# A change to a kernel

A Trainium2 kernel in raw Bass. Each change is traced through the code before it is run; then its result is given, and at the end why.

## The inputs

From the reference program:

~~~python
kernel_name = 'mk_decoder_preln_d2_seqx_r4_7cac3d'
~~~

The reference program's inputs, by name, type and shape:

~~~text
x: float32 [2, 1024, 256]
ctx_1024: float32 [2, 77, 256]
fside_BxSxS2_0: float32 [2, 1024, 77]
L0_attn_in_proj_w: float32 [1024, 256]
L0_attn_conv_w: float32 [512, 1, 4]
L0_attn_conv_b: float32 [512]
L0_attn_x_proj_w: float32 [48, 512]
L0_attn_dt_proj_w: float32 [512, 16]
L0_attn_dt_proj_b: float32 [512]
L0_attn_A_log: float32 [512, 16]
L0_attn_D: float32 [512]
L0_attn_out_proj_w: float32 [256, 512]
L0_xattn_Wq: float32 [256, 256]
L0_xattn_bq: float32 [256]
L0_xattn_Wk: float32 [256, 256]
L0_xattn_bk: float32 [256]
L0_xattn_Wv: float32 [256, 256]
L0_xattn_bv: float32 [256]
L0_xattn_Wo: float32 [256, 256]
L0_xattn_bo: float32 [256]
L0_xattn_distance_scaling: float32 []
L0_ffn_wg: float32 [256, 8]
L0_ffn_w1: float32 [8, 256, 1024]
L0_ffn_w2: float32 [8, 1024, 256]
L1_attn_ln1_g: float32 [256]
L1_attn_ln1_b: float32 [256]
L1_attn_ln2_g: float32 [256]
L1_attn_ln2_b: float32 [256]
L1_attn_ln3_g: float32 [256]
L1_attn_ln3_b: float32 [256]
L1_attn_w_pot: float32 [256, 2]
L1_attn_b_pot: float32 [2]
L1_attn_w_bk: float32 [2, 256]
L1_attn_b_bk: float32 [256]
L1_attn_w_qkv: float32 [256, 1536]
L1_attn_b_qkv: float32 [1536]
L1_attn_w_out: float32 [512, 256]
L1_attn_b_out: float32 [256]
L1_attn_w_ff1: float32 [256, 1024]
L1_attn_b_ff1: float32 [1024]
L1_attn_w_ff2: float32 [1024, 256]
L1_attn_b_ff2: float32 [256]
L1_xattn_Wq: float32 [256, 256]
L1_xattn_bq: float32 [256]
L1_xattn_Wk: float32 [256, 256]
L1_xattn_bk: float32 [256]
L1_xattn_Wv: float32 [256, 256]
L1_xattn_bv: float32 [256]
L1_xattn_Wo: float32 [256, 256]
L1_xattn_bo: float32 [256]
L1_ffn_gate_w: float32 [8, 256]
L1_ffn_w1: float32 [8, 1024, 256]
L1_ffn_w2: float32 [8, 256, 1024]
L1_ffn_w3: float32 [8, 1024, 256]
~~~

## The kernel

This version passes the check below. Parts that the changes do not touch are left out, as marked.

~~~python
from contextlib import ExitStack
import concourse.bass as bass
from concourse import mybir
from concourse.bass import ds
ALU = mybir.AluOpType
ACT = mybir.ActivationFunctionType
F32 = mybir.dt.float32
BF16 = mybir.dt.bfloat16
U32 = mybir.dt.uint32
AX_X = mybir.AxisListType.X
P = 128
B, S, D = 2, 1024, 256
T = B * S
NT = T // P
# ... lines 15 to 39 left out
class LayerNorm:
# ... lines 41 to 65 left out
    def act(self, act):
# ... lines 67 to 70 left out
        for t in range(NT):
            act.wait_ge(self.tp_ready, t + 1)
            bank = self.banks[t % len(self.banks)]
            if self.gain is None:
                act.activation(self.dstT[:, :, t * P:(t + 1) * P],
                               bank[:, 0:D].rearrange("p (k n) -> p k n", k=KD), ACT.Copy).then_inc(self.xt_ready, 1)
            else:
                for k in range(KD):
                    ins = act.activation(self.dstT[:, k, t * P:(t + 1) * P], bank[:, k * P:(k + 1) * P], ACT.Identity,
                                         bias=self.bias[:, k:k + 1], scale=self.gain[:, k:k + 1])
# ... lines 81 to 111 left out
    g.ps = ctx.enter_context(nc.psum_tensor("ps", [P, 8, 512], F32))
    g.PS = [g.ps[:, i, :] for i in range(8)]
# ... lines 114 to 134 left out
HB = S // 512
RING = 3
def mamba(g, a):
    nc = g.nc
    PS = g.PS
    with ExitStack() as ctx:
# ... lines 141 to 179 left out
        y_ready, y_used, gy_ready = sem("y_ready"), sem("y_used"), sem("gy_ready")
        o_ready, o_used = sem("o_ready"), sem("o_used")
# ... lines 182 to 188 left out
        with nc.Block() as block:
# ... lines 190 to 194 left out
            def _(pool):
# ... lines 196 to 202 left out
                with pool.Fori(0, B) as b:
                    for blk in range(NBLK):
                        for it in range(ITS):
                            n, c = it // CPB, CPB * blk + it % CPB
                            step = blk * ITS + it
                            if it == 0:
                                pool.wait_ge(dtx_ready, (b + 1) * CI * HB)
# ... lines 210 to 216 left out
            def _(pe):
# ... lines 218 to 220 left out
                with pe.Fori(0, B) as b:
# ... lines 222 to 224 left out
                    for f in range(2 * CI):
                        for h in range(HB):
# ... lines 227 to 233 left out
                    for h in range(HB):
# ... lines 235 to 240 left out
                    for h in range(HB):
# ... lines 242 to 251 left out
                    def broadcast(blk, n):
                        m = blk * NS + n
                        for w in range(2):
                            for h in range(HB):
# ... lines 256 to 262 left out
                    for blk in range(NBLK):
                        if blk == 0:
                            broadcast(0, 0)
                        for it in range(ITS):
# ... lines 267 to 270 left out
                            if it < CPB:
# ... lines 272 to 274 left out
                                else:
                                    pe.wait_ge(y_used, b * (NBLK * 4) + 4 * blk)
                            pe.wait_ge(hc_ready, b * (NBLK * ITS) + step + 1)
                            for h in range(HB):
# ... lines 279 to 281 left out
                    for t in range(TB):
                        if t == 0:
                            pe.wait_ge(gy_ready, (b + 1) * CI * HB)
# ... lines 285 to 289 left out
                        ins.then_inc(o_ready, 1)
            @block.scalar
            def _(act):
# ... lines 293 to 298 left out
                with act.Fori(0, B) as b:
# ... lines 300 to 303 left out
                    for f in range(2 * CI):
                        for h in range(HB):
                            act.wait_ge(in_ready, b * 16 + k + 1)
                            if f < CI:
                                dst, fn = XC[:, f, DC - 1 + h * 512:DC - 1 + (h + 1) * 512], ACT.Copy
# ... lines 309 to 312 left out
                    for h in range(HB):
# ... lines 314 to 317 left out
                    for h in range(HB):
                        act.wait_ge(xp_ready, b * 2 + h + 1)
                        act.activation(XP[0:112, h * 512:(h + 1) * 512], PS[4 + h][0:112, :], ACT.Copy).then_inc(xp_used, 1)
                    ch.enter(b, 8)
                    for k in range(CI * HB):
# ... lines 323 to 328 left out
                        ch(act.activation(V(1, k), V(0, k), ACT.Exp, scale=-1.0))
                        act.activation(V(2, k), V(1, k), ACT.Ln, bias=1.0).then_inc(log_ready, 1)
                    for blk in range(NBLK):
                        def copy_bc(n):
                            m = blk * NS + n
                            for w in range(2):
                                for h in range(HB):
# ... lines 336 to 339 left out
                                    act.activation(BC[:, w, n % 2, h * 512:(h + 1) * 512], PS[4 + 2 * w + h][:, :],
                                                   ACT.Copy).then_inc(bc_copied, 1)
                        for it in range(ITS):
# ... lines 343 to 350 left out
                            act.activation(dA[:, step % RING, :], DT[:, c, :], ACT.Exp,
                                           scale=nA[:, c, n:n + 1]).then_inc(da_ready, 1)
                ch.leave(B)
            @block.vector
            def _(dve):
# ... lines 356 to 359 left out
                with dve.Fori(0, B) as b:
                    dve.wait_ge(o_ready, b * TB)
                    ch.enter(b, HB * CI * 3 + HB * 5 + HB * CI * 5)
                    for h in range(HB):
# ... lines 364 to 374 left out
                    for h in range(HB):
# ... lines 376 to 388 left out
                    for k in range(CI * HB):
# ... lines 390 to 403 left out
                    for blk in range(NBLK):
# ... lines 405 to 419 left out
                        for c in range(CPB):
                            for h in range(HB):
                                cc_, s = CPB * blk + c, slice(h * 512, (h + 1) * 512)
                                dve.scalar_tensor_tensor(GY[:, cc_, s], XS[:, cc_, s], skip[:, cc_:cc_ + 1],
                                                         PS[2 * c + h][:, :], ALU.mult, ALU.add).then_inc(y_used, 1)
                                dve.wait_ge(y_used, b * 8 + 4 * blk + 2 * c + h + 1)
                                dve.tensor_tensor(GY[:, cc_, s], GY[:, cc_, s], Z[:, cc_, s], ALU.mult).then_inc(gy_ready, 1)
                    for t in range(TB):
                        dve.wait_ge(o_ready, b * TB + t + 1)
# ... lines 429 to 438 left out
def attention(g, a, pre, sparse):
    nc = g.nc
    ps, PS = g.ps, g.PS
    with ExitStack() as ctx:
# ... lines 443 to 481 left out
        bo_added = sem("bo_added")
        k_ready, kt_ready, kbd_ready = sem("k_ready"), sem("kt_ready"), sem("kbd_ready")
# ... lines 484 to 488 left out
        tpa_ready, pta_ready, ot_ready, otc_ready, o_ready, x_ready = (
            sem("tpa_ready"), sem("pta_ready"), sem("ot_ready"), sem("otc_ready"), sem("o_ready"), sem("x_ready"))
# ... lines 491 to 499 left out
        with nc.Block() as block:
# ... lines 501 to 524 left out
            def _(pool):
# ... lines 526 to 540 left out
                with pool.Fori(0, NT) as i:
                    pool.wait_ge(ln.xn_ready, i + 1)
                    row = g.X[:, ds(i, 1), :].rearrange("p a d -> p (a d)")
                    pool.tensor_tensor(row, row, bo[:, :], ALU.add).then_inc(bo_added, 1)
# ... lines 545 to 552 left out
            def _(pe):
# ... lines 554 to 566 left out
                pe.wait_ge(kt_ready, KD)
# ... lines 568 to 641 left out
                for i in range(NT + 2):
                    if not sparse:
                        round_(i + 2)
                    elif i >= 2:
                        if i >= 3:
                            pe.wait_ge(x_ready, i - 2)
                        project(i - 2).then_inc(o_ready, 1)
# ... lines 649 to 653 left out
            def _(act):
                act.wait_ge(loaded, ALL)
                ch = Chain(act, act_chain)
                if not sparse:
# ... lines 658 to 661 left out
                    act.activation(LB[:, :, :], LB[:, :, :], ACT.Copy, scale=scaling[:, 1:2]).then_inc(lb_ready, 1)
                act.activation(bq[:, :], bq[:, :], ACT.Copy, scale=HD ** -0.5).then_inc(bq_scaled, 1)
                for k in range(KD):
                    act.wait_ge(k_ready, k + 1)
                    act.activation(KT[:, k, :], PS[4 + k][:, 0:B * SK], ACT.Identity, bias=bk[:, k:k + 1]).then_inc(kt_ready, 1)
# ... lines 667 to 669 left out
                for j in range(T // 512):
                    for f in range(KD):
                        act.wait_ge(q_ready, k + 1)
                        act.activation(QT[:, f, j * 512:(j + 1) * 512], PS[4 + k % 2][:, :], ACT.Identity,
                                       bias=bq[:, f:f + 1], scale=HD ** -0.5).then_inc(q_used, 1)
                        k += 1
                def out_steps(i, u):
                    fn = ACT.Relu if sparse else ACT.Copy
# ... lines 678 to 684 left out
                if sparse:
                    with act.Fori(0, NT // 2) as j:
                        for u in range(2):
                            act.wait_ge(sc_ready, 2 * j + u + 1)
                            act.activation(SC[:, ds(2 * j + u, 1), :, :].rearrange("p a (q h) s -> p (a q) (h s)", q=4),
                                           score_view(4 * u), ACT.Copy).then_inc(sc_copied, 1)
# ... lines 691 to 693 left out
                def outputs(i, u):
                    act.wait_ge(ot_ready, i + 1)
                    act.activation(OT[:, u, :], PS[7][:, 0:D], ACT.Copy).then_inc(otc_ready, 1)
# ... lines 697 to 711 left out
            def _(dve):
# ... lines 713 to 719 left out
                for h in range(2):
                    for b in range(B):
                        dve.wait_ge(kt_ready, h + 1)
# ... lines 723 to 777 left out
                dve.wait_ge(bo_added, NT)
                if sparse:
# ... lines 780 to 783 left out
                    def output(i):
                        dve.wait_ge(o_ready, i + 1)
# ... lines 786 to 895 left out
def ffn0(g, a):
    nc, PS = g.nc, g.PS
    with ExitStack() as ctx:
# ... lines 899 to 923 left out
        with nc.Block() as block:
# ... lines 925 to 1006 left out
            def _(act):
# ... lines 1008 to 1010 left out
                for e in range(E):
                    for s in range(CB):
                        act.wait_ge(dtp_ready, CB * e + s + 1)
                        act.activation(DIT[:, e % 2, :, s * P:(s + 1) * P], PS[s][:, 0:D].rearrange("p (k n) -> p k n", k=KD),
                                       ACT.Copy).then_inc(dit_ready, 1)
                    for s in range(CB):
# ... lines 1017 to 1019 left out
                        act.activation(EO[:, e % 2, s, :], PS[5 + s][:, 0:D], ACT.Copy).then_inc(eo_copied, 1)
# ... lines 1021 to 1055 left out
def ffn1(g, a):
    nc, PS = g.nc, g.PS
    I32 = mybir.dt.int32
    with ExitStack() as ctx:
# ... lines 1060 to 1096 left out
        with nc.Block() as block:
# ... lines 1098 to 1207 left out
            def _(act):
# ... lines 1209 to 1212 left out
                def rows(k):
                    act.wait_ge(dtp_ready, k + 1)
                    act.activation(DIT[:, k % 2, :, :], PS[6][:, 0:D].rearrange("p (k n) -> p k n", k=KD), ACT.Copy).then_inc(dit_ready, 1)
                rows(0)
                for k in range(MB + 1):
# ... lines 1218 to 1222 left out
                    if k >= 1:
                        for hf in range(2):
                            act.wait_ge(htp_ready, 2 * (k - 1) + hf + 1)
                            act.activation(HT[:, (k - 1) % 2, 4 * hf:4 * hf + 4, :], PS[4][:, :].rearrange("p (c n) -> p c n", c=4),
                                           ACT.Copy).then_inc(ht_ready, 1)
# ... lines 1228 to 1230 left out
                        act.activation(EO[:, (k - 1) % 2, :], PS[7 if k % 2 else 5][:, 0:D], ACT.Copy).then_inc(eo_copied, 1)
# ... lines 1232 to 1314 left out
ETA, DT_STEP, FLOOR = 0.1, 0.01, 0.1
# ... lines 1316 to 1326 left out
def resolvent(g, a, Hrow, XN, gamma):
    nc, PS = g.nc, g.PS
    with ExitStack() as ctx:
# ... lines 1330 to 1365 left out
        with nc.Block() as block:
# ... lines 1367 to 1416 left out
            def _(act):
# ... lines 1418 to 1424 left out
                for q, t in enumerate((sp, sg)):
                    act.wait_ge(abs_in, q + 1)
                    ch(act.activation(t[:, 1, :], t[:, 0, :], ACT.Abs))
                    ch(act.activation(t[:, 2, :], t[:, 1, :], ACT.Exp, scale=-1.0))
# ... lines 1429 to 1533 left out
def hebbian(g, a, Hrow, XN, gamma):
    nc, PS, ps = g.nc, g.PS, g.ps
    NP = PAIRS
    with ExitStack() as ctx:
# ... lines 1538 to 1546 left out
        ks, dec = sb("ks", [P, NT]), sb("dec", [P, NT])
# ... lines 1548 to 1550 left out
        KS = sb("KS", [P, 2, NP * P])
        QS = sb("QS", [P, 2, NP, P])
        PTm = sb("PTm", [P, 2, 2 * NP, P])
        HB = sb("HB", [P, 2, NP, P])
        WS = sb("WS", [P, NP, P])
        KVm = sb("KVm", [P, NP, P])
        ln = LayerNorm(g, ctx, "h_ln", Hrow, XN, g.XT, PS[0:4], g2, b2)
        loaded, chain, act_chain, consts = sem("loaded"), sem("chain"), sem("act_chain"), sem("consts")
        lc_ready, lc_copied, lb_ready, lb_used, dm_in, dm_out, eb_ready = (
            sem(n) for n in ("lc_ready", "lc_copied", "lb_ready", "lb_used", "dm_in", "dm_out", "eb_ready"))
        bo_added, ws_clear = sem("bo_added"), sem("ws_clear")
        qk_ready, qk_used, v_ready, vv_ready, vp_ready = (sem(n) for n in ("qk_ready", "qk_used", "v_ready", "vv_ready", "vp_ready"))
        kt_ready, ks_ready, s_ready, pt_ready, qs_ready = (sem(n) for n in ("kt_ready", "ks_ready", "s_ready", "pt_ready", "qs_ready"))
        o_ready, hb_ready, kv_ready, ws_ready, y_ready, y_used = (
            sem(n) for n in ("o_ready", "hb_ready", "kv_ready", "ws_ready", "y_ready", "y_used"))
        names = [(g2[:, :], "h_g2"), (b2[:, :], "h_b2"), (w_qkv[:, :, :], "h_w_qkv"), (w_out[:, :, :], "h_w_out"),
                 (b_qk[:, :], "h_b_qk"), (b_v[:, :], "h_b_v"), (b_out[:, :], "h_b_out")]
        ALL = 16 * len(names)
        GT = 4
        with nc.Block() as block:
            @block.sync
            def _(s):
                for dst, name in names:
                    src = a[name]
                    if src.shape[0] == 1:
                        src = src.to_broadcast([P, src.shape[1]])
                    s.dma_start(dst, src).then_inc(loaded, 16)
            @block.gpsimd
            def _(pool):
                pool.memset(blockd[:, :], 0.0).then_inc(consts, 1)
                pool.memset(VP[:, :, :, :], 0.0).then_inc(consts, 1)
                pool.wait_ge(consts, 2)
                pool.memset(blockd[0:HDW, 0:HDW], 1.0).then_inc(consts, 1)
                pool.wait_ge(consts, 3)
                pool.memset(blockd[HDW:P, HDW:P], 1.0).then_inc(consts, 1)
                pool.wait_ge(consts, 4)
                pool.wait_ge(loaded, ALL)
                for t in range(NT):
                    pool.wait_ge(ln.xn_ready, t + 1)
                    pool.tensor_tensor(Hrow[:, t, :], Hrow[:, t, :], b_out[:, :], ALU.add).then_inc(bo_added, 1)
                for t in range(NT):
                    r = t % 2
                    pool.wait_ge(vv_ready, t + 1)
                    if t >= 2:
                        pool.wait_ge(o_ready, t - 1)
                    v = VV[:, r, :].rearrange("p (q h e) -> p q h e", h=2, e=HDW)
                    vp = VP[:, r, :, :].rearrange("p (q h) e -> p q h e", h=2)
                    pool.tensor_copy(vp[:, :, 0, 0:HDW], v[:, :, 0, :]).then_inc(vp_ready, 1)
                    pool.tensor_copy(vp[:, :, 1, HDW:P], v[:, :, 1, :]).then_inc(vp_ready, 1)
                    pool.wait_ge(qk_used, 8 * (t // GT + 1))
                    pool.wait_ge(eb_ready, 4)
                    tt = t % GT
                    pool.tensor_tensor(QS[:, r, :, :], QK[:, (t // GT) % 2, 0:NP, tt * P:(tt + 1) * P],
                                       EB[:, t:t + 1, :].to_broadcast([P, NP, P]), ALU.mult).then_inc(qs_ready, 1)
            @block.tensor
            def _(pe):
                ln.pe(pe)
                pe.matmul(PS[4][:, 0:NT], g.upper[:, :], gamma[:, :], start=True, stop=True).then_inc(lc_ready, 1)
                pe.matmul(PS[5][:, 0:NT], g.ones[:, :], gamma[:, :], start=True, stop=True).then_inc(lc_ready, 1)
                for j in range(4):
                    if j >= 2:
                        pe.wait_ge(lb_used, j - 1)
                    for c in range(4):
                        t = 4 * j + c
                        ins = pe.matmul(PS[6 + j % 2][:, c * P:(c + 1) * P], gamma[:, t:t + 1].to_broadcast([P, P]), g.upper[:, :],
                                        start=True, stop=True)
                    ins.then_inc(lb_ready, 1)
                pe.wait_ge(loaded, ALL)
                def group(j):
                    pe.wait_ge(ln.xt_ready, GT * (j + 1) if j else NT)
                    for f in range(2 * NP):
                        n = 8 * j + f
                        if n >= 2:
                            pe.wait_ge(qk_used, n - 1)
                        for kd in range(KD):
                            ins = pe.matmul(PS[n % 2][:, :], w_qkv[:, kd, f * P:(f + 1) * P], g.XT[:, kd, j * 512:(j + 1) * 512],
                                            start=(kd == 0), stop=(kd == KD - 1))
                        ins.then_inc(qk_ready, 1)
                def tile_in(t):
                    r, tt = (t // GT) % 2, t % GT
                    if t >= 1:
                        pe.wait_ge(vv_ready, t)
                    for kd in range(KD):
                        ins = pe.matmul(PS[2][:, :], g.XT[:, kd, t * P:(t + 1) * P], w_qkv[:, kd, 2 * NP * P:3 * NP * P],
                                        start=(kd == 0), stop=(kd == KD - 1))
                    ins.then_inc(v_ready, 1)
# ... lines 1637 to 1642 stand in the diff
                    if t >= 1:
                        pe.wait_ge(pt_ready, t)
                    else:
                        pe.wait_ge(lc_copied, 2)
                    for h in range(2 * NP):
                        q, lo = h // 2, HDW * (h % 2)
                        ins = pe.matmul(PS[4 + h % 2][:, q * P:(q + 1) * P], QK[lo:lo + HDW, r, NP + q, tt * P:(tt + 1) * P],
                                        QK[lo:lo + HDW, r, q, tt * P:(tt + 1) * P], start=True, stop=True)
                    ins.then_inc(s_ready, 1)
                def tile_out(t):
                    r = t % 2
                    pe.wait_ge(pt_ready, t + 1)
                    pe.wait_ge(vp_ready, 2 * (t + 1))
                    pe.wait_ge(qs_ready, t + 1)
                    if t >= 1:
                        pe.wait_ge(hb_ready, t)
                        pe.wait_ge(ws_ready, t)
                    else:
                        pe.wait_ge(lb_used, 4)
                        pe.wait_ge(consts, 4)
                        pe.wait_ge(ws_clear, 1)
                    for q in range(NP):
                        out = PS[6][:, q * P:(q + 1) * P]
                        for h in range(2):
                            pe.matmul(out, VP[:, r, 2 * q + h, :], PTm[:, r, h * NP + q, :], start=(h == 0), stop=False)
                        ins = pe.matmul(out, WS[:, q, :], QS[:, r, q, :], start=False, stop=True)
                    ins.then_inc(o_ready, 1)
                    pe.wait_ge(ks_ready, t + 1)
                    for q in range(NP):
                        ins = pe.matmul(PS[7][:, q * P:(q + 1) * P], KS[:, r, q * P:(q + 1) * P], VV[:, r, q * P:(q + 1) * P],
# ... lines 1673 to 1688 stand in the diff
                act.wait_ge(loaded, ALL)
                ln.act(act)
                for q, (dst, bank) in enumerate(((Lc, 4), (Lt, 5))):
                    act.wait_ge(lc_ready, q + 1)
                    act.activation(dst[:, :], PS[bank][:, 0:NT], ACT.Copy).then_inc(lc_copied, 1)
                for j in range(4):
                    act.wait_ge(lb_ready, j + 1)
                    act.activation(EB[:, 4 * j:4 * j + 4, :], PS[6 + j % 2][:, :].rearrange("p (t n) -> p t n", n=P), ACT.Exp,
                                   scale=-DT_STEP).then_inc(eb_ready, 1)
                act.wait_ge(dm_in, 1)
# ... lines 1699 to 1718 stand in the diff
                ln.dve(dve)
                dve.wait_ge(lc_copied, 2)
                for j in range(4):
                    dve.wait_ge(eb_ready, j + 1)
                    for c in range(4):
                        t = 4 * j + c
                        ins = dve.tensor_scalar(DM[:, t, :], PS[6 + j % 2][:, c * P:(c + 1) * P], Lc[:, t:t + 1], 0.0,
                                                ALU.subtract, ALU.max)
                    ins.then_inc(lb_used, 1)
                dve.tensor_tensor(ks[:, :], Lt[:, :], Lc[:, :], ALU.subtract).then_inc(dm_in, 1)
                dve.wait_ge(dm_out, 1)
                ch.add(dve.tensor_scalar(ks[:, :], ks[:, :], ETA, None, ALU.mult))
                ch.add(dve.tensor_scalar(DM[:, :, :], DM[:, :, :], ETA, None, ALU.mult))
                ch.sync()
                ch(dve.tensor_tensor(DM[:, :, :], DM[:, :, :], g.upper[:, :].unsqueeze(1).to_broadcast([P, NT, P]), ALU.mult))
                dve.sem_inc(dm_out, 1)
                dve.memset(WS[:, :, :], 0.0).then_inc(ws_clear, 1)
# ... lines 1736 to 1742 stand in the diff
                        dve.wait_ge(kv_ready, t - 1)
                        dve.wait_ge(vp_ready, 2 * (t - 1))
                    dve.tensor_tensor(VV[:, r, :], PS[2][:, :], b_v[:, :], ALU.add).then_inc(vv_ready, 1)
                    dve.wait_ge(s_ready, t + 1)
                    if t >= 2:
# ... lines 1748 to 1753 stand in the diff
                        dve.memset(WS[:, :, :], 0.0).then_inc(ws_ready, 1)
                    else:
                        ch(dve.tensor_tensor(KVm[:, :, :], PS[7][:, :].rearrange("p (q n) -> p q n", n=P),
                                             blockd[:, :].unsqueeze(1).to_broadcast([P, NP, P]), ALU.mult))
# ... lines 1758 to 1765 stand in the diff
        sb = lambda n, s, dt=F32: ctx.enter_context(nc.sbuf_tensor("g_" + n, s, dt))
        sem = g.semaphores("g_")
        g3, b3 = sb("g3", [P, KD]), sb("b3", [P, KD])
        w1, w2 = sb("w1", [P, KD, F]), sb("w2", [P, FC, D])
        bf1, bf2 = sb("bf1", [P, FC]), sb("bf2", [P, D])
        GH = sb("GH", [P, 2, FC, 512])
        ln = LayerNorm(g, ctx, "g_ln", Hrow, XN, g.XT, PS[0:4], g3, b3)
        loaded, sums = sem("loaded"), sem("sums")
        h_ready, h_used, y_ready, y_used = sem("h_ready"), sem("h_used"), sem("y_ready"), sem("y_used")
        names = [(g3[:, :], "h_g3"), (b3[:, :], "h_b3"), (w1[:, :, :], "h_w_ff1"), (w2[:, :, :], "h_w_ff2"),
                 (bf1[:, :], "h_b_ff1"), (bf2[:, :], "h_b_ff2")]
        ALL = 16 * len(names)
        with nc.Block() as block:
            @block.sync
            def _(s):
                for dst, name in names:
                    src = a[name]
                    if src.shape[0] == 1:
                        src = src.to_broadcast([P, src.shape[1]])
                    s.dma_start(dst, src).then_inc(loaded, 16)
            @block.gpsimd
            def _(pool):
                pool.wait_ge(loaded, ALL)
                for t in range(NT):
                    pool.tensor_tensor(g.X[:, t, :], g.X[:, t, :], bf2[:, :], ALU.add).then_inc(sums, 1)
                for t in range(NT):
                    pool.wait_ge(sums, NT + t)
                    pool.tensor_tensor(g.X[:, t, :], g.X[:, t, :], Hrow[:, t, :], ALU.add).then_inc(sums, 1)
            @block.tensor
            def _(pe):
                ln.pe(pe)
                pe.wait_ge(loaded, ALL)
                def up(j):
                    pe.wait_ge(ln.xt_ready, 4 * (j + 1) if j else NT)
                    for f in range(FC):
                        n = FC * j + f
                        if n >= 4:
                            pe.wait_ge(h_used, n - 3)
                        for kd in range(KD):
                            ins = pe.matmul(PS[n % 4][:, :], w1[:, kd, f * P:(f + 1) * P], g.XT[:, kd, j * 512:(j + 1) * 512],
                                            start=(kd == 0), stop=(kd == KD - 1))
                        ins.then_inc(h_ready, 1)
                def down(j):
                    pe.wait_ge(h_used, FC * (j + 1))
                    for c in range(4):
                        t = 4 * j + c
                        if t >= 4:
                            pe.wait_ge(y_used, t - 3)
                        for f in range(FC):
                            ins = pe.matmul(PS[4 + t % 4][:, 0:D], GH[:, j % 2, f, c * P:(c + 1) * P], w2[:, f, :],
                                            start=(f == 0), stop=(f == FC - 1))
                        ins.then_inc(y_ready, 1)
                up(0)
                for j in range(4):
                    if j + 1 < 4:
                        up(j + 1)
                    down(j)
            @block.scalar
            def _(act):
                act.wait_ge(loaded, ALL)
                ln.act(act)
                for n in range(4 * FC):
                    j, f = n // FC, n % FC
                    act.wait_ge(h_ready, n + 1)
                    if j >= 2:
                        act.wait_ge(y_ready, 4 * (j - 1))
                    act.activation(GH[:, j % 2, f, :], PS[n % 4][:, :], ACT.Gelu_apprx_tanh, bias=bf1[:, f:f + 1]).then_inc(h_used, 1)
            @block.vector
            def _(dve):
                ln.dve(dve)
                dve.wait_ge(sums, 2 * NT)
                for t in range(NT):
                    dve.wait_ge(y_ready, t + 1)
                    dve.tensor_tensor(g.X[:, t, :], g.X[:, t, :], PS[4 + t % 4][:, 0:D], ALU.add).then_inc(y_used, 1)
STAGES = [mamba, xattn0, ffn0, mixer1, xattn1, ffn1]
def build(nc, a, out, which=range(6)):
    g = G(nc)
    with ExitStack() as ctx:
        setup(g, ctx, a)
        g.end_stage()
# ... lines 1846 to 1918 left out
~~~

## The check

Each version is built for the chip and then run in the instruction-level simulator with its race detector on. The run must end, and the outputs must be finite and agree with the reference within bounds. A version can fail by a data race, a semaphore race, a deadlock, NaN or inf, wrong values, a read of memory that it has not written, or a refusal by the build. The simulator fills memory that was never written with NaN and refuses most reads of bytes that still belong to an earlier tile.

## Change 1, to the kernel above

~~~diff
--- before.py
+++ after.py
@@ -1637,6 +1637,8 @@
                     pe.wait_ge(qk_used, 8 * (t // GT + 1))
                     if t >= 1:
                         pe.wait_ge(ks_ready, t)
+                    if t >= 2:
+                        pe.wait_ge(y_used, t - 1)
                     for q in range(NP):
                         ins = pe.transpose(PS[3][:, q * P:(q + 1) * P], QK[:, r, NP + q, tt * P:(tt + 1) * P], g.ident[:, :])
                     ins.then_inc(kt_ready, 1)
@@ -1673,16 +1675,19 @@
                                         start=True, stop=True)
                     ins.then_inc(kv_ready, 1)
                     pe.wait_ge(hb_ready, t + 1)
-                    pe.wait_ge(ks_ready, t + 1)
+                    pe.wait_ge(ks_ready, min(t + 2, NT))
+                    if t == NT - 1:
+                        pe.wait_ge(y_used, t)
                     for q in range(NP):
                         ins = pe.matmul(PS[3][:, 0:D], HB[:, r, q, :], w_out[:, q, :], start=(q == 0), stop=(q == NP - 1))
                     ins.then_inc(y_ready, 1)
-                    pe.wait_ge(y_used, t + 1)
-                for t in range(NT):
-                    if t % GT == 0:
+                for t in range(NT + 1):
+                    if t < NT and t % GT == 0:
                         group(t // GT)
-                    tile_in(t)
-                    tile_out(t)
+                    if t < NT:
+                        tile_in(t)
+                    if t >= 1:
+                        tile_out(t - 1)
             @block.scalar
             def _(act):
                 ch = Chain(act, act_chain)
@@ -1699,20 +1704,24 @@
                 act.activation(DM[:, :, :], DM[:, :, :], ACT.Exp, scale=-DT_STEP)
                 act.activation(ks[:, :], ks[:, :], ACT.Exp, scale=-DT_STEP)
                 act.activation(dec[:, :], Lt[:, :], ACT.Exp, scale=-DT_STEP).then_inc(dm_out, 1)
-                for t in range(NT):
-                    if t % GT == 0:
+                for t in range(NT + 1):
+                    if t < NT and t % GT == 0:
                         for f in range(2 * NP):
                             n = 8 * (t // GT) + f
                             act.wait_ge(qk_ready, n + 1)
                             act.activation(QK[:, (t // GT) % 2, f, :], PS[n % 2][:, :], ACT.Identity, bias=b_qk[:, f:f + 1]).then_inc(qk_used, 1)
-                    act.wait_ge(kt_ready, t + 1)
-                    if t == 0:
-                        act.wait_ge(dm_out, 2)
-                    if t >= 2:
-                        act.wait_ge(kv_ready, t - 1)
-                    act.activation(KS[:, t % 2, :], PS[3][:, :], ACT.Copy, scale=ks[:, t:t + 1]).then_inc(ks_ready, 1)
-                    act.wait_ge(o_ready, t + 1)
-                    act.activation(HB[:, t % 2, :, :], PS[6][:, :].rearrange("p (q n) -> p q n", n=P), ACT.Copy).then_inc(hb_ready, 1)
+                    if t < NT:
+                        act.wait_ge(kt_ready, t + 1)
+                        if t == 0:
+                            act.wait_ge(dm_out, 2)
+                        if t >= 2:
+                            act.wait_ge(kv_ready, t - 1)
+                        act.activation(KS[:, t % 2, :], PS[3][:, :], ACT.Copy, scale=ks[:, t:t + 1]).then_inc(ks_ready, 1)
+                    if t >= 1:
+                        act.wait_ge(o_ready, t)
+                        if t >= 3:
+                            act.wait_ge(y_ready, t - 2)
+                        act.activation(HB[:, (t - 1) % 2, :, :], PS[6][:, :].rearrange("p (q n) -> p q n", n=P), ACT.Copy).then_inc(hb_ready, 1)
             @block.vector
             def _(dve):
                 ch = Chain(dve, chain)
@@ -1736,7 +1745,7 @@
                 dve.wait_ge(consts, 4)
                 dve.wait_ge(ws_clear, 1)
                 dve.wait_ge(loaded, ALL)
-                for t in range(NT):
+                def tile_in(t):
                     r = t % 2
                     dve.wait_ge(v_ready, t + 1)
                     if t >= 2:
@@ -1748,6 +1757,7 @@
                         dve.wait_ge(o_ready, t - 1)
                     dve.tensor_tensor(PTm[:, r, :, :], ps[:, 4:6, :].rearrange("p b (h n) -> p (b h) n", n=P),
                                       DM[:, t:t + 1, :].to_broadcast([P, 2 * NP, P]), ALU.mult).then_inc(pt_ready, 1)
+                def tile_out(t):
                     dve.wait_ge(kv_ready, t + 1)
                     dve.wait_ge(o_ready, t + 1)
                     if t % TB == TB - 1:
@@ -1758,8 +1768,13 @@
                         dve.scalar_tensor_tensor(WS[:, :, :], WS[:, :, :], dec[:, t:t + 1], KVm[:, :, :], ALU.mult, ALU.add).then_inc(ws_ready, 1)
                     dve.wait_ge(ws_ready, t + 1)
                     dve.wait_ge(y_ready, t + 1)
-                    dve.wait_ge(bo_added, NT)
                     dve.tensor_tensor(Hrow[:, t, :], Hrow[:, t, :], PS[3][:, 0:D], ALU.add).then_inc(y_used, 1)
+                dve.wait_ge(bo_added, NT)
+                for t in range(NT + 1):
+                    if t < NT:
+                        tile_in(t)
+                    if t >= 1:
+                        tile_out(t - 1)
 def gelu_ffn(g, a, Hrow, XN):
     nc, PS = g.nc, g.PS
     with ExitStack() as ctx:
~~~

### Trace

1. Hunks, in order.
- PE `tile_in`: a new wait `y_used >= t - 1` for t >= 2, ahead of the transposes into PS[3].
- PE `tile_out`: the wait before the y matmul into PS[3] becomes `ks_ready >= min(t + 2, NT)`; at t = NT-1 there is also `y_used >= t`; the closing `y_used >= t + 1` goes.
- PE loop: NT + 1 trips, `tile_in(t)` then `tile_out(t - 1)`.
- ACT loop: the same skew, KS(t) then HB(t-1), with a new wait `y_ready >= t - 2` for t >= 3.
- DVE: the body is split into `tile_in` (VV, PTm) and `tile_out` (KVm, WS, Hrow); `bo_added` is waited once before the loop.
- Pool code is unchanged. NT is 16, GT is 4.

2. In the tile loop PS[3] has two uses: transposes of tile t (read by ACT as KS) and y of tile t (columns 0:D, read by DVE). The PE order is now T0, T1, y0, T2, y1, ..., T15, y14, y15.
- T1 waits `ks_ready >= 1`, so KS(0) has finished reading.
- y0 waits `ks_ready >= 2`, so KS(1) has read T1.
- T2 waits `ks_ready >= 2` and `y_used >= 1`: y0 has been consumed.
- Middle, t = 7: T7 follows y5 and waits `y_used >= 6`, which counts tiles 0..5. y6 follows T7 and waits `ks_ready >= 8`, which is KS(7).
- End: y14 waits `ks_ready >= 16`. y15 has no transpose before it, so it must wait for DVE's read of y14; `pe.wait_ge(y_used, t)` with t = 15 counts tiles 0..14.

Every switch of owner of the bank is ordered, so neither a data race nor a bank collision arises there.

3. Can the removed `pe.wait_ge(y_used, t + 1)` have protected something else? HB reuse did not depend on it: ACT's HB(t) could only follow y(t-1), because it waits for o(t), which PE issues behind y(t-1). HB(t-1) now writes slot (t-1)%2, last read by y of tile t-3. At trip 3, HB(2) writes slot 0 and waits `y_ready >= 1`, which is y0. At trip 16, HB(15) waits `y_ready >= 14`, whose last count is y13, slot 1. Trips 1 and 2 write fresh slots. The added wait names the reader directly; `o_ready >= t` already covers it, since PE issues o(t-1) behind y(t-3).

4. PS[6], PS[7] and WS.
- o(t) waits `hb_ready >= t`, so HB(t-1) has drained PS[6].
- o(0) waits `lb_used >= 4`, and DVE raises that only after `eb_ready`, so both early readers of PS[6] and PS[7] are done.
- kv(t) overwrites PS[7], read by the KVm product of tile t-1. `ws_ready >= t` stands at the head of `tile_out`, and the WS update consumes KVm; the `Chain` body is left out, but those adjacent lines are unchanged by the split.
- DVE writes WS(t) only after `o_ready >= t + 1`, and o(t+1) waits `ws_ready >= t + 1`. The recurrence and the memset at t%TB == TB-1 keep their tile order.

5. Double-buffered SBUF, now that `tile_in(t)` runs before `tile_out(t-1)`.
- KS(t) waits `kv_ready >= t - 1`, the reader of slot t-2. At trip 1, KS(1) takes slot 1 while kv0 still needs slot 0: disjoint.
- VV(t) waits `kv_ready >= t - 1` and `vp_ready >= 2 * (t - 1)`, both readers of tile t-2. At t = 2 these are kv0 and the two copies of tile 0.
- PTm(t) waits `o_ready >= t - 1`, which is o(t-2).
- VP(t) and QS(t) on Pool wait `o_ready >= t - 1`, the same reader.

A skew of one tile keeps two tiles live, and all four buffers have two slots.

6. QK slots turn over per group. Group 2 writes slot 0 at trip 8. The old PE readers (tiles 0..3) are transposes and scores of earlier trips, and the PSUM page of the Trainium skill says matmuls start and complete in program order, so `qk_ready` of group 2 covers them. Pool's QS(3) read slot 0; o(3) at PE trip 4 waited `qs_ready >= 4`, before group 2. ACT's wait on `qk_ready` thus inherits that order.

7. Scores and v. PS[2] is rewritten after `vv_ready >= t`; PS[4] and PS[5] after `pt_ready >= t`; S0 waits `lc_copied >= 2`. DVE `tile_in(1)` now runs before `tile_out(0)`, and its inputs v1 and s1 come from PE `tile_in(1)`, which needs only vv0, KS(0) and PTm(0).

8. Is there a cycle of waits? First trips:
- PE in(0), then in(1): needs `vv_ready >= 1` and `pt_ready >= 1` from DVE in(0), and `ks_ready >= 1` from ACT trip 0. ACT trip 0 needs only `qk_ready` of group 0, kt0 and `dm_out >= 2`, the last raised by DVE before its loop.
- PE out(0): o0 needs Pool tile 0 (VV0, qk_used 8, EB) and pt0. kv0 needs ks 1. y0 needs hb 1 and ks 2. ACT trip 1 performs KS(1) from kt1, which PE has already issued, then HB(0) from o0.
- DVE out(0) needs kv0, o0 and y0, all issued by PE trip 1. PE in(2) needs `y_used >= 1`, which is DVE trip 1.

Trip 8: PE starts group 2, whose `qk_used` comes from ACT trip 8. ACT reaches that after HB(6), which needs o6 and y4, both issued by PE by trip 7. PE out(6) in trip 7 needs ks 8 and hb 7, both ACT trip 7. Pool tile 8 needs o6 and vv8, behind it.

Trip 15: y14 needs ks 16, KS(15), from T15 of the same trip. Trip 16: only out(15) runs; ACT has HB(15) alone, DVE out(15) alone, and `y_used >= 15` came from DVE trip 15. Every wait points to an earlier trip, or to an earlier place in the same trip.

9. The moved `dve.wait_ge(bo_added, NT)`: could DVE stall ahead of something Pool needs for it? Pool raises `bo_added` sixteen times before its tile loop, waiting only on `consts`, `loaded` and `ln.xn_ready`, which DVE supplied in `ln.dve`. Hrow is therefore final before `tile_out(0)` adds to it. No cycle.

10. Semaphore uniqueness: `y_used`, `y_ready`, `ks_ready` and `hb_ready` are each raised by a single engine, once per tile in order, so no new wait can be met by a different increment. `r` in PE `tile_out` is still set locally; DVE `tile_out` uses no `r`. Operands and engines are unchanged.

11. No PE wait now covers the last `y_used`, so the final Hrow add relies on the end of the block. That code is left out. The printed `gelu_ffn` likewise has no printed wait for its last `y_used`, and buffers freed by the stage need an ordering across engines anyway; nothing printed shows a failure.

12. Weighing: no fault was found. The riskiest new access is y15 into PS[3] directly behind y14, closed by `pe.wait_ge(y_used, t)`. Expected outcome: the version passes, with the unseen block end as the residual doubt.

Verdict before the run: it passes the check (chance of passing: 93 in 100).

### Result

The version passed the check.

## Why change 1 passed

A near version failed with a data race:

~~~text
PsumBankConflict: PSUM bank conflict (core 0): PE WRITE(ps) and the earlier DVE READ(ps) both use PSUM bank 3, partitions 0-31, and nothing orders them: the earlier instruction is DVE instruction #1602 and engine PE is only synchronized with DVE instructions through #1601.
Prior Instruction I-8956 : DVE TensorTensor wait:S[h_y_ready]>=15 out=[dt.float32@Hrow_set+3584:[[4096, 128], [1, 256]]] in=[dt.float32@Hrow_set+3584:[[4096, 128], [1, 256]], dt.float32@ps_set+1536:[[4096, 128], [1, 256]]] op=AluOpType.add  update:S[h_y_used]++1
[cut]
~~~

From that version to this one:

~~~diff
--- before.py
+++ after.py
@@ -1677,4 +1677,6 @@
                     pe.wait_ge(hb_ready, t + 1)
                     pe.wait_ge(ks_ready, min(t + 2, NT))
+                    if t == NT - 1:
+                        pe.wait_ge(y_used, t)
                     for q in range(NP):
                         ins = pe.matmul(PS[3][:, 0:D], HB[:, r, q, :], w_out[:, q, :], start=(q == 0), stop=(q == NP - 1))
~~~

PS[3] holds both the transposes of a tile, which ACT reads as KS, and y, which DVE reads in the Hrow add. With the skew, PE order is T1, y0, T2, y1, up to T15, y14, y15. From y1 to y14, each y follows a transpose that waited `pe.wait_ge(y_used, t - 1)`, so the previous y had been consumed, and `ks_ready >= min(t + 2, NT)` says that transpose has been read.

The easiest break is the last trip: no transpose stands between y14 and y15. `ks_ready >= 16` was already met for y14, and `hb_ready >= 16` orders ACT, not DVE. Only `if t == NT - 1:` with `pe.wait_ge(y_used, t)` makes PE wait for the fifteenth add.

The near version lacks those two lines. Its message names a PE write to bank 3 against the DVE add that waits `S[h_y_ready]>=15` on `Hrow_set+3584`, which is row 14 at 256 columns a row: y15 over y14, with nothing ordering the read of y14 before it. PE was synchronized through DVE instruction #1601 and the add is #1602.

The rule, from the message and the PSUM page, is that two engines' accesses to one bank and quadrant must be ordered.

On a chip. No chip run of this version is shown, and a pass in the simulator leaves that open.

The trace in hindsight. The forecast was right. Step 2 decided it: it found that "y15 has no transpose before it" and closed that with the wait on 15 counts; the near version's message confirms this pair. One count is false: step 5 says "all four buffers" where it lists five (KS, VV, PTm, VP and QS); each is indexed by tile parity, so its argument holds. Step 4 left the `Chain` body unseen and step 11 the block end; the pass settles both doubts for the simulator only.

To carry over. When a loop is skewed so that one user of a shared PSUM bank carries the wait for another, run the last trip by hand, where that user no longer appears, and check that a direct wait on the bank's reader takes its place.
